# A change to a kernel

A Trainium2 kernel in raw Bass. Each change is traced through the code before it is run; then its result is given, and at the end why.

## The reference

~~~python
import numpy as np
import jax
import jax.numpy as jnp
def _softmax(x, axis=-1):
    return jax.nn.softmax(x, axis=axis)
def _gelu(x):
    return jax.nn.gelu(x, approximate=True)
def _silu(x):
    return jax.nn.silu(x)
def _sigmoid(x):
    return jax.nn.sigmoid(x)
def _layernorm(x, axis=-1, eps=1e-05):
    m = jnp.mean(x, axis=axis, keepdims=True)
    v = jnp.var(x, axis=axis, keepdims=True)
    return (x - m) / jnp.sqrt(v + eps)
def _scatter_add(tgt, idx, src, axis=0):
    return tgt.at[idx].add(src)
def _segment_sum(src, seg, n):
    return jax.ops.segment_sum(src, seg, n)
kernel_name = 'mk_recurrent_d1_jaxref_r8_d2db1f'
def setup_inputs(seed: int=0):
    np.random.seed(seed)
    _w = jnp.asarray
    def _L0_attn_setup():
        import jax, jax.numpy as jnp
        import numpy as np
        import math
        HIDDEN = 512
        NUM_HEADS = 32
        HEAD_DIM = HIDDEN // NUM_HEADS
        SCALE = 1.0 / HEAD_DIM
        def _alibi_slopes(n_heads: int) -> np.ndarray:
            cp2 = 2 ** math.floor(math.log2(n_heads))
            base = 2 ** (-2 ** (-(math.log2(cp2) - 3)))
            slopes = base ** np.arange(1, cp2 + 1, dtype=np.float32)
            if cp2 != n_heads:
                extra_base = 2 ** (-2 ** (-(math.log2(2 * cp2) - 3)))
                n_rem = min(cp2, n_heads - cp2)
                extra = extra_base ** np.arange(1, 1 + 2 * n_rem, 2, dtype=np.float32)
                slopes = np.concatenate([slopes, extra])
            return slopes.astype(np.float32)
        key = jax.random.key(seed)
        k1, k2, k3, k4, k5 = jax.random.split(key, 5)
        B, S = (2, 256)
        return {'hidden_states': jax.random.normal(k1, (B, S, HIDDEN), dtype=jnp.float32), 'w_attn': jax.random.normal(k2, (HIDDEN, 3 * HIDDEN), dtype=jnp.float32) * 0.02, 'b_attn': jnp.zeros((3 * HIDDEN,), dtype=jnp.float32), 'w_proj': jax.random.normal(k3, (HIDDEN, HIDDEN), dtype=jnp.float32) * 0.02, 'b_proj': jnp.zeros((HIDDEN,), dtype=jnp.float32)}
    _L0_attn_in = _L0_attn_setup()
    def _L0_ffn_setup():
        import jax, jax.numpy as jnp
        import numpy as np
        B, T, D_IN, D_OUT = (8, 256, 512, 512)
        N_LORAS, RANK = (16, 32)
        SCALING = 1.0
        key = jax.random.key(seed)
        ks = jax.random.split(key, 8)
        std = 1.0 / D_IN ** 0.5
        x = jax.random.normal(ks[0], (B, T, D_IN), dtype=jnp.float32)
        idx = jax.random.randint(ks[1], (B,), 0, N_LORAS)
        gate = jax.nn.one_hot(idx, N_LORAS, dtype=jnp.float32)
        kernel = jax.random.normal(ks[2], (D_IN, D_OUT), dtype=jnp.float32) * std
        bias = jnp.zeros((D_OUT,), dtype=jnp.float32)
        lora_A = jax.random.normal(ks[3], (N_LORAS, RANK, D_IN), dtype=jnp.float32) * std
        lora_B = jax.random.normal(ks[4], (N_LORAS, D_OUT, RANK), dtype=jnp.float32) * 0.01
        lora_A_shared = jax.random.normal(ks[5], (RANK, D_IN), dtype=jnp.float32) * std
        lora_B_shared = jax.random.normal(ks[6], (D_OUT, RANK), dtype=jnp.float32) * 0.01
        return {'x': x, 'gate': gate, 'kernel': kernel, 'bias': bias, 'lora_A': lora_A, 'lora_B': lora_B, 'lora_A_shared': lora_A_shared, 'lora_B_shared': lora_B_shared}
    _L0_ffn_in = _L0_ffn_setup()
    _d = {'L0_attn_hidden_states': _L0_attn_in['hidden_states'], 'L0_attn_w_attn': _L0_attn_in['w_attn'], 'L0_attn_b_attn': _L0_attn_in['b_attn'], 'L0_attn_w_proj': _L0_attn_in['w_proj'], 'L0_attn_b_proj': _L0_attn_in['b_proj'], 'L0_ffn_gate': _L0_ffn_in['gate'], 'L0_ffn_kernel': _L0_ffn_in['kernel'], 'L0_ffn_bias': _L0_ffn_in['bias'], 'L0_ffn_lora_A': _L0_ffn_in['lora_A'], 'L0_ffn_lora_B': _L0_ffn_in['lora_B'], 'L0_ffn_lora_A_shared': _L0_ffn_in['lora_A_shared'], 'L0_ffn_lora_B_shared': _L0_ffn_in['lora_B_shared']}
    _x0 = _d['L0_attn_hidden_states']
    _d['L0_attn_hidden_states'] = jax.random.normal(jax.random.fold_in(jax.random.key(seed), 1), (2, 1024, 512), dtype=_x0.dtype)
    del _x0
    return _d
def reference(L0_attn_hidden_states, L0_attn_w_attn, L0_attn_b_attn, L0_attn_w_proj, L0_attn_b_proj, L0_ffn_gate, L0_ffn_kernel, L0_ffn_bias, L0_ffn_lora_A, L0_ffn_lora_B, L0_ffn_lora_A_shared, L0_ffn_lora_B_shared):
    def _L0_attn_ref(hidden_states, w_attn, b_attn, w_proj, b_proj):
        import jax, jax.numpy as jnp
        import numpy as np
        import math
        HIDDEN = 512
        NUM_HEADS = 32
        HEAD_DIM = HIDDEN // NUM_HEADS
        SCALE = 1.0 / HEAD_DIM
        def _alibi_slopes(n_heads: int) -> np.ndarray:
            cp2 = 2 ** math.floor(math.log2(n_heads))
            base = 2 ** (-2 ** (-(math.log2(cp2) - 3)))
            slopes = base ** np.arange(1, cp2 + 1, dtype=np.float32)
            if cp2 != n_heads:
                extra_base = 2 ** (-2 ** (-(math.log2(2 * cp2) - 3)))
                n_rem = min(cp2, n_heads - cp2)
                extra = extra_base ** np.arange(1, 1 + 2 * n_rem, 2, dtype=np.float32)
                slopes = np.concatenate([slopes, extra])
            return slopes.astype(np.float32)
        B, S, _ = hidden_states.shape
        H, D = (NUM_HEADS, HEAD_DIM)
        qkv = hidden_states @ w_attn + b_attn
        q, k, v = jnp.split(qkv, 3, axis=-1)
        q = q.reshape(B, S, H, D)
        k = k.reshape(B, S, H, D)
        v = v.reshape(B, S, H, D)
        scores = jnp.einsum('bqhd,bkhd->bhqk', q, k) * SCALE
        slopes = jnp.asarray(_alibi_slopes(H))
        pos = jnp.arange(S)
        rel = pos[None, :] - pos[:, None]
        bias = slopes[:, None, None] * rel[None, :, :]
        causal = rel <= 0
        scores = jnp.where(causal[None, None], scores + bias[None], -jnp.inf)
        attn = jax.nn.softmax(scores, axis=-1)
        out = jnp.einsum('bhqk,bkhd->bqhd', attn, v).reshape(B, S, HIDDEN)
        return out @ w_proj + b_proj
    def _L0_ffn_ref(x, gate, kernel, bias, lora_A, lora_B, lora_A_shared, lora_B_shared):
        import jax, jax.numpy as jnp
        import numpy as np
        B, T, D_IN, D_OUT = (8, 256, 512, 512)
        N_LORAS, RANK = (16, 32)
        SCALING = 1.0
        base_out = jnp.matmul(x, kernel) + bias
        b = gate.shape[0]
        x_flat = x.reshape(b, -1, x.shape[-1])
        A_eff = jnp.einsum('bn,nri->bri', gate, lora_A)
        B_eff = jnp.einsum('bn,nor->bor', gate, lora_B)
        Ax = jnp.einsum('bri,bti->btr', A_eff, x_flat)
        delta_flat = jnp.einsum('bor,btr->bto', B_eff, Ax)
        Ax_s = jnp.einsum('ri,bti->btr', lora_A_shared, x_flat)
        delta_flat = delta_flat + jnp.einsum('or,btr->bto', lora_B_shared, Ax_s)
        delta = delta_flat.reshape(x.shape[:-1] + (kernel.shape[-1],))
        return base_out + (SCALING * delta).astype(base_out.dtype)
    x = L0_attn_hidden_states
    xn = _layernorm(x, axis=-1)
    s = _L0_attn_ref(xn, L0_attn_w_attn, L0_attn_b_attn, L0_attn_w_proj, L0_attn_b_proj)
    g = _silu(_L0_ffn_ref(xn, L0_ffn_gate, L0_ffn_kernel, L0_ffn_bias, L0_ffn_lora_A, L0_ffn_lora_B, L0_ffn_lora_A_shared, L0_ffn_lora_B_shared))
    x = x + s * g
    return x
_drawn_inputs = setup_inputs
def setup_inputs(seed=0):
    import zlib
    import numpy as np
    out = dict(_drawn_inputs(seed))
    spreads = {'L0_attn_b_attn': (0.0, 0.304), 'L0_attn_b_proj': (0.0, 0.1), 'L0_ffn_bias': (0.0, 2.0)}
    factors = {'L0_ffn_gate': 8.0,
     'L0_ffn_lora_A': 8.0,
     'L0_ffn_lora_B': 8.0,
     'L0_ffn_lora_A_shared': 29.329,
     'L0_ffn_lora_B_shared': 29.511,
     'L0_ffn_kernel': 8.0}
    for name, (base, spread) in spreads.items():
        noise = np.random.default_rng([zlib.crc32(name.encode()), seed]).standard_normal(out[name].shape)
        drawn = base * np.exp(spread * noise) if base else spread * noise
        out[name] = jnp.asarray(drawn.astype(out[name].dtype))
    for name, factor in factors.items():
        out[name] = (out[name] * factor).astype(out[name].dtype)
    return out
~~~

## The kernel

This version passes the check below. Parts that the changes do not touch are left out, as marked.

~~~python
from contextlib import ExitStack
import concourse.bass as bass
from concourse import mybir
F32 = mybir.dt.float32
BF16 = mybir.dt.bfloat16
F16 = mybir.dt.float16
I32 = mybir.dt.int32
ALU = mybir.AluOpType
AX = mybir.AxisListType
ACT = mybir.ActivationFunctionType
P = 128
BATCH, SEQ, HID = 2, 1024, 512
TOK = BATCH * SEQ
HEADS = 32
HD = HID // HEADS
KT = HID // P
HG = 4
DT_HEADS = P // HD
DTS = HEADS // DT_HEADS
STEPS = 4
CH = 512
CHUNKS = SEQ // CH
QT = SEQ // P
CT = CH // P
PIECES = 3
HALF = 64
PAIRS = HG // 2
PROD = 3 * HD
ALIBI0 = PROD
# ... lines 30 to 35 stand in the diff
NEGROWS = 16 * 2
NEG_UNIT = 2.0 ** 6
TWICE = {1.0: float.fromhex('0x1.0078p-7'), NEG_UNIT: float.fromhex('0x1.00a8p+41')}
QK_TOP = 2.0 ** 7
QK_CAP = 2.0
SCALE = 1.0 / HD
NEG = -3.0e38
EPS = 1e-5
HALVES = 2
PASSES = [(0, 0), (0, 1), (1, 0)]
X_SCALE = 2.0 ** 11
W_SCALE = 2.0 ** 14
# ... lines 48 to 50 left out
LORAS, RANK, GROUPS = 16, 32, 8
# ... lines 52 to 54 left out
UNITS = [(c, kb) for c in range(CHUNKS) for kb in range(CT * (c + 1))]
NU = len(UNITS)
SLOTS = 8
ROW = [t % 2 * (QT // 2) + t // 2 for t in range(QT)]
def slots(t, at):
    return ROW[t] * SLOTS + at
FILLS = [(((4, 0, 4),), slots(4, 0)), (((0, 0, 1), (2, 0, 3)), slots(0, 7)), (((5, 0, 4),), slots(5, 2)),
         (((1, 0, 2), (3, 0, 2)), slots(1, 6)), (((6, 0, 4),), slots(6, 3)), (((4, 4, 1), (6, 4, 3)), slots(4, 7)),
         (((7, 0, 4),), slots(7, 0)), (((3, 2, 2), (5, 4, 2)), slots(3, 6)), (((7, 4, 4),), slots(7, 4))]
MAXES = [(2 * pair + half, f) for pair in range(PAIRS) for f in range(len(FILLS)) for half in range(2)]
NM = len(MAXES)
PER_UNIT = NM // NU
HALF_U, HALF_M = NU // 2, NM // 2
RING = 3
QUARTER = CH // 2
PER_FFN = 4
FIRST_MAXES = [(0, i) for i in range(NM)] + [(1, i) for i in range(HALF_M)]
PARTS = [(1, range(DTS - 1)), (0, range(DTS)), (1, range(DTS - 1, DTS))]
NORMAL_AT = {0: (0, 0), 2: (0, 1), **{CT + n: at for n, at in enumerate([(0, 2), *((1, j) for j in range(DTS))])}}
LINKS = 3
NT = TOK // P
QK_AT = (3, 7)
# ... lines 77 to 82 stand in the diff
    return CH - max(0, kb - CT * c) * P
def diagonal(n):
    c, kb = UNITS[n]
    return kb >= CT * c
def maxes_of(n, near, far):
    if n < HALF_U:
        return [(1, HALF_M + PER_UNIT * n + i) for i in range(PER_UNIT)] if near else []
    return [(2, PER_UNIT * (n - HALF_U) + i) for i in range(PER_UNIT)] if far else []
def rows_of(half, n):
    return slice(half * HALF, half * HALF + n)
class Plan:
    def __init__(self, u, last):
        after = STEPS - 1 - u if last else STEPS
        self.near, self.far = after >= 1, after >= 2
        self.qk = after >= 3
        self.v = after >= 2
        self.neg = after >= 1
class Tally:
    def __init__(self, n=0):
        self.n = n
    def add(self, k=1):
        self.n += k
        return self.n
def attention_and_gate(nc, x, w_qk, w_v, b_qk, b_v, w_proj, b_proj, gate, w_ffn, b_ffn, lora_a, lora_b,
                       lora_as, lora_bs, ident_d, ident16_d, identb_d, mask_d, maskb_d, alibi_d, pick_d, ones_d, out):
    ctx = ExitStack()
    with ctx:
        def sb(name, shape, dt):
            return ctx.enter_context(nc.sbuf_tensor(name, shape, dt))
        def sem(name):
            return ctx.enter_context(nc.semaphore(name))
        sums_d = nc.dram_tensor("sums_d", [HEADS, TOK], F32, kind="Internal").ap()
        inv_d = nc.dram_tensor("inv_d", [HEADS, TOK], F32, kind="Internal").ap()
        alibi16_d = nc.dram_tensor("alibi16_d", [HEADS // HG, 2, PIECES, PAIRS * SEQ], F16, kind="Internal").ap()
        g_d = nc.dram_tensor("g_d", [TOK, HID], F32, kind="Internal").ap()
        xs = sb("xs", [P, HALVES, KT, TOK], F16)
        att = sb("att", [P, KT, TOK], F32)
        qks = [sb(f"qks{i}", [P, 2, PAIRS, SEQ], F16) for i in range(STEPS)]
        sc = [sb(f"sc{i}", [P, 2 * PAIRS, SEQ], F16) for i in range(STEPS)]
        va = [sb(f"va{b}", [P, QT, DT_HEADS, VC], F32) for b in range(BATCH)]
        probs = [sb(f"probs{i}", [P, HG, CH], F32) for i in range(3)]
        wqk = [sb(f"wqk{g}", [P, KT, P], F32) for g in range(2)]
        wv = sb("wv", [P, KT, P], F32)
        wqks = [sb(f"wqks{g}", [P, HALVES, KT, P], F16) for g in range(2)]
        wvs = sb("wvs", [P, HALVES, KT, P], F16)
# ... lines 128 to 138 left out
        ident16 = sb("ident16", [P, P], F16)
# ... lines 140 to 146 left out
        qk = sb("qk", [P, SEQ], F32)
        pieces = sb("pieces", [P, HALVES, SEQ], F16)
        raw = [sb(f"raw{c}", [P, CH], F32) for c in range(CHUNKS)]
        maskb = sb("maskb", [P, 2, P], BF16)
        ident = sb("ident", [P, P], F32)
        identb = sb("identb", [P, 2, P], BF16)
        junk = sb("junk", [P, 2, CH], BF16)
        tops = sb("tops", [P, HG * QT * SLOTS], F32)
        top = sb("top", [P, HG * QT], F32)
# ... lines 156 to 161 stand in the diff
        rstd = sb("rstd", [P, 4], F32)
        small = sb("small", [P, 352], F32)
        bfb = sb("bfb", [P, HID], F32)
        def pb(name, shape):
            return ctx.enter_context(nc.psum_tensor(name, shape, F32))
        fillp = [pb(f"fillp{i}", [P, CH]) for i in range(RING)]
        stp = [pb(f"stp{i}", [P, 2, CH]) for i in range(2)]
        accp = pb("accp", [P, CH])
        at_all = [accp[:, 0:2 * P], accp[:, 2 * P:4 * P]]
        ring = [stp[0][:, 0, :], stp[0][:, 1, :], stp[1][:, 0, :], stp[1][:, 1, :]]
# ... lines 172 to 206 left out
        s_misc = sem("s_misc")
        s_hi = sem("s_hi")
        s_v = sem("s_v")
        s_mid = sem("s_mid")
        s_bqk = sem("s_bqk")
        s_bscaled = sem("s_bscaled")
        s_alibi = sem("s_alibi")
# ... lines 214 to 219 stand in the diff
        s_neg = sem("s_neg")
        s_negT = sem("s_negT")
# ... lines 222 to 227 stand in the diff
        s_sums = sem("s_sums")
        s_inv = sem("s_inv")
        s_invst = sem("s_invst")
        s_invb = [sem(f"s_invb{p}") for p in range(len(PARTS))]
        s_am = sem("s_am")
        s_as = sem("s_as")
# ... lines 234 to 248 left out
        def q_of(u, half, rows, pair, lo, hi):
            return qks[u][rows_of(half, rows), 0, pair, lo:hi]
        def k_of(u, half, rows, pair, lo, hi):
            return qks[u][rows_of(half, rows), 1, pair, lo:hi]
        xin = [*probs, va[1][:, :, :, :].rearrange("p a b c -> p (a b c)").rearrange("p (t d) -> p t d", t=4)]
# ... lines 254 to 256 left out
        acat = att[:, 3, :].bitcast(F16).rearrange("p (a k g r) -> p a k g r", a=HALVES, k=KT, g=GROUPS)
        wfs = att[:, 1, :].bitcast(F16).rearrange("p (a k o) -> p a k o", a=HALVES, k=KT)
        watt = att[:, 0:3, :].rearrange("p a n -> p (a n)")
        step_tiles = [t[:, :, :, :].rearrange("p a b n -> p (a b) n") for t in qks]
        xp = [t.rearrange("p a b -> p (a b)").rearrange("p (a t d) -> p a t d", a=HALVES, t=4)
              for t in (sc[2][:, :, :], sc[3][:, :, :], step_tiles[2], step_tiles[3])]
        alibi_in = junk[:, :, :].rearrange("p a b -> p (a b)")[0:DTS * 2 * PIECES * HG, :]
        alibi_out = alibi_in.bitcast(F16)
# ... lines 265 to 269 left out
        wf = probs[0]
# ... lines 271 to 277 left out
        g_t = [probs[1 + i // 4][:, i % 4, :] for i in range(8)]
        invb = [[f32view(t)[:, j * SEQ:(j + 1) * SEQ] for t in pair for j in range(2)]
                for pair in ((sc[0], sc[1]), (sc[2], sc[3]))]
        wp = f32view(step_tiles[0]).rearrange("p (k o) -> p k o", k=KT)
        va_t = [t[:, :, :, :].rearrange("p a b c -> p (a b c)").rearrange("p (t d) -> p t d", t=4) for t in va]
        xt = [f32view(step_tiles[2]).rearrange("p (t d) -> p t d", t=4), probs[0], probs[1], probs[2]]
        gt = [va_t[0], va_t[1], *(f32view(t).rearrange("p (t d) -> p t d", t=4) for t in (step_tiles[1], step_tiles[3]))]
        y_t = [t[:, :, :].rearrange("p k n -> p (k n)") for t in (wqk[1], wv)]
        atp = xs
        wpp = [t.rearrange("p (k o) -> p k o", k=KT)
               for t in (pieces[:, 0:2, :].rearrange("p a n -> p (a n)"), qk[:, :].bitcast(F16))]
        flat = [t[:, :, :, :].rearrange("p a k n -> p (a k n)").bitcast(F32) for t in wqks]
        spare = wqk[0][:, :, :].rearrange("p k n -> p (k n)")
# ... lines 291 to 293 left out
        def dt_of(trip, ahead):
            return trip + ahead // STEPS
        def repeated(a, at, n):
            return bass.AP(tensor=a.tensor, offset=a.offset, ap=[*a.ap[:at], [0, n], *a.ap[at:]])
# ... lines 298 to 301 left out
        def _(sp):
            def load_x(i, lo, hi, sem):
                sp.dma_start(xin[i][:, lo:hi, :],
                             x[(4 * i + lo) * P:(4 * i + hi) * P, :].rearrange("(t p) d -> p t d", p=P)).then_inc(sem, 16)
            def load_wqk(g, dt):
                sp.dma_start(wqk[g][:, :, :], w_qk[bass.ds(dt * 2 + g, 1)].rearrange("g (k p) n -> p (g k) n", p=P))\
# ... lines 308 to 310 left out
            def load_wv(dt):
                sp.dma_start(wv[:, :, :], w_v.rearrange("(k p) n -> p k n", p=P)[:, :, bass.ds(dt * P, P)])\
# ... lines 313 to 343 left out
            for tile, src in ((identb, identb_d), (maskb, maskb_d)):
                for half in range(2):
                    sp.dma_start(tile[rows_of(half, HALF), :, :], src.rearrange("(e p) n -> p e n", p=HALF)).then_inc(s_const, 16)
            pieced = Tally()
            negs = Tally()
            vs = Tally()
            accs = Tally()
            def stack(trip, ahead):
                u = ahead % STEPS
                pieced.add()
                sp.wait_ge(s_lo, pieced.n * CHUNKS)
                for a, order in enumerate((Q_PIECES, K_PIECES)):
                    for r, piece in enumerate(order):
                        for half in range(2):
                            to, src = half * HALF + r * HD, a * 64
                            sp.dma_start(qks[u][to:to + HD, a, :, :],
                                         pieces[src + half:src + 64:2, piece, :]).then_inc(s_stack, 16)
                group = 2 * dt_of(trip, ahead) + u % 2
                for half in range(2):
                    to = half * HALF + ALIBI0
                    sp.dma_start(qks[u][to:to + PIECES, 1, :, :].rearrange("p h n -> p (h n)"),
                                 alibi16_d[bass.ds(group, 1), half].rearrange("g p n -> (g p) n")).then_inc(s_stack, 16)
            def neg_rows(trip, ahead):
                u = ahead % STEPS
                negs.add()
                sp.wait_ge(s_negT, negs.n)
                for half in range(2):
                    to, src = half * HALF + NEGMAX0, half * HALVES * PAIRS * QT
                    sp.dma_start(qks[u][to:to + HALVES, 0, :, :],
                                 negmaxT[src:src + HALVES * PAIRS * QT, :]).then_inc(s_negrows, 16)
            def store_raw(trip, u, c):
# ... lines 375 to 378 left out
                at = b * SEQ + c * CH
                sp.dma_start(att[g * 64:(g + 1) * 64, bass.ds(dt, 1), at:at + CH],
                             raw[c][0:P:2, :]).then_inc(s_raw[c], 16)
                sp.dma_start(sums_d[bass.ds(dt * DT_HEADS + g * HG, HG), at:at + CH],
                             raw[c][1:P:VC, :]).then_inc(s_raw[c], 16)
            sp.wait_ge(s_unit, 1)
            for half in range(2):
                sp.dma_start(alibi16_d[:, half].rearrange("g a (h n) -> g a h n", h=PAIRS),
                             alibi_out[half:DTS * 2 * PIECES * HG:2, :]).then_inc(s_alibi, 16)
            sp.wait_ge(s_alibi, 48)
            sp.wait_ge(s_ones, 2)
            stack(0, 0)
            sp.wait_ge(s_le, 12)
            for g in range(GROUPS):
                sp.dma_start(bcat[g // 4][0:RANK, g % 4, :], beff[(g % 4) * RANK:(g % 4 + 1) * RANK, g // 4, :])\
                  .then_inc(s_bcat, 16)
            for t in bcat:
# ... lines 396 to 401 stand in the diff
            for c in range(CHUNKS):
                sp.sem_inc(s_raw[c], 32)
            def step(trip, u, last):
                plan = Plan(u, last)
                if not last and u < 2:
                    load_wqk(u, dt_of(trip, STEPS))
                if not last and u == 2:
                    sp.wait_ge(s_v, vs.n)
                    load_wv(dt_of(trip, STEPS))
# ... lines 411 to 415 left out
                if plan.qk:
                    stack(trip, u + 3)
            for trip in range(DTS - 1):
                for u in range(STEPS):
# ... lines 420 to 425 left out
            def sums_in(p, steps):
                for c in range(CHUNKS):
                    sp.wait_ge(s_raw[c], 32 * (1 + STEPS * (DTS - 1) + steps))
# ... lines 429 to 439 left out
            def load_xg(i):
                rows = slice(i * 4 * P, (i + 1) * 4 * P)
                sp.dma_start(xt[i][:, :, :], x[rows, :].rearrange("(t p) d -> p t d", p=P)).then_inc(s_xg[i], 16)
                sp.dma_start(gt[i][:, :, :], g_d[rows, :].rearrange("(t p) d -> p t d", p=P)).then_inc(s_xg[i], 16)
            for u in range(STEPS):
# ... lines 445 to 476 left out
        def _(pe):
            def transposes(i):
                for t in range(4):
# ... lines 480 to 483 left out
                    for a in range(HALVES):
                        for k in range(KT):
                            o = (a * KT + k) * P
                            m = pe.transpose(ring[n % 4].bitcast(F16)[:, o:o + P], xp[i][:, a, t, k * P:(k + 1) * P],
# ... lines 488 to 495 left out
            def lora_prep(between):
                uses = Tally()
# ... lines 498 to 523 left out
                for half in range(2):
                    if half == 1:
                        between()
                    b = bank()
                    if half == 0:
                        pe.wait_ge(s_le, KT)
                    for k in range(KT):
                        m = pe.matmul(b[:, :], gsel[:, k * 256 + half * P:k * 256 + (half + 1) * P], lbT[:, k, :],
                                      start=(k == 0), stop=(k == KT - 1))
                    m.then_inc(s_lp, 1)
            qks, vs, negTs = Tally(), Tally(), Tally()
            splits = Tally()
            stacked = Tally()
            maxed = Tally()
            negd = Tally()
            negrows = Tally()
# ... lines 540 to 545 stand in the diff
                    before, count = users[-RING]
                    pe.wait_ge(before, count)
                banks.append(len(users) % RING)
                users.append((freed, tally.add()))
                return fillp[banks[-1]]
            at_part = []
            def misc_bank(first, freed, tally):
# ... lines 553 to 555 left out
            def qk_part(trip, ahead, lo, n, k, then=None):
                u = ahead % STEPS
                g, b = u % 2, u // 2
                bank = misc_bank(k == 0, s_hi, qks)
                if k == 0 and lo == 0 and b == 0:
                    splits.add()
                    pe.wait_ge(s_wlo, splits.n)
                for wa, xa in PASSES:
                    m = pe.matmul(bank[:, 0:n], wqks[g][:, wa, k, :],
                                  xs[:, xa, k, b * SEQ + lo:b * SEQ + lo + n],
# ... lines 566 to 569 left out
            def v_part(trip, b, tt, t, of):
# ... lines 571 to 574 left out
                for k in range(KT):
                    for wa, xa in PASSES:
                        m = pe.matmul(bank[:, t * P:(t + 1) * P],
                                      xs[:, xa, k, (b * QT + tt + t) * P:(b * QT + tt + t + 1) * P], wvs[:, wa, k, :],
# ... lines 579 to 582 left out
            def max_part(trip, ahead, i):
                u = ahead % STEPS
                h, f = MAXES[i]
                half, pair = h % 2, h // 2
# ... lines 587 to 589 left out
                to, at = next_bank(max_banks, s_mx_free, maxed), 0
                runs, _ = FILLS[f]
                for t, first, segments in runs:
                    w = segments * P
                    own = first + segments - 1 == t
                    m = pe.matmul(to[:, at:at + w], q_of(u, half, ROWS_MAX, pair, t * P, (t + 1) * P),
                                  k_of(u, half, ROWS_MAX, pair, first * P, first * P + w), start=True,
                                  stop=not own)
                    at += w
                    if own:
                        rows = rows_of(half, HALF)
                        for e in range(2):
                            lo = at - P + e * HALF
                            m = pe.matmul(to[:, lo:lo + HALF], maskb[rows, e, :], identb[rows, e, e * HALF:(e + 1) * HALF],
                                          start=False, stop=(e == 1))
                m.then_inc(s_mx, 1)
            def neg_part(trip):
                bank = misc_bank(True, s_negT, negTs)
                negd.add()
                pe.wait_ge(s_neg, negd.n)
                m = pe.matmul(bank[0:HALVES * HG * QT, 0:P],
                              negmax[:, :, :, :].rearrange("p a b t -> p (a b t)"),
                              ident16[:, :], start=True, stop=True)
                m.then_inc(s_misc, 1)
            def score_part(trip, u, n, pair):
                first = 1 - MAXES[maxed.n % NM - 1][0] % 2
# ... lines 616 to 635 stand in the diff
                c, kb = UNITS[n]
# ... lines 637 to 643 stand in the diff
                for h in range(HG):
                    m = pe.matmul(accp[VC * h:VC * (h + 1), CH - w:CH], va[b][:, kb, g * HG + h, :],
                                  probs[(exps.n // 2 - 1) % 3][:, h, 0:w], start=(kb == 0),
                                  stop=(n == NU - 1 or UNITS[n + 1][0] != c))
                m.then_inc(s_pv, 1)
            pe.wait_ge(s_ident, 32)
            def qk_all(ahead, c):
                for k in range(KT):
                    qk_part(0, ahead, c * CH, CH, k)
            def v_all(half):
                for t in range(4):
                    v_part(0, 0, 4 * half, t, 4)
# ... lines 656 to 689 left out
            for i in range(NT):
# ... lines 691 to 706 left out
                if i in QK_AT:
                    qk_all(2, QK_AT.index(i))
# ... lines 709 to 712 left out
            for pair in range(2):
                pe.wait_ge(s_z, NT - 2 + 2 * pair)
                score_part(0, 0, 0, pair)
            def fill(trip, u, n, plan, part):
                what, *at = FILL.get(n, ("",))
                if what == "qk" and plan.qk and part < 2:
                    for k in range(KT // 2 * part, KT // 2 * (part + 1)):
                        qk_part(trip, u + 3, at[0] * QUARTER, QUARTER, k)
                if what == "v" and plan.v and part < 2:
                    v_part(trip, (u // 2 + 1) % 2, 4 * (u % 2) + 2 * at[0], part, 2)
                if what == "neg" and plan.neg and part == 2:
                    neg_part(trip)
            def step(trip, u, last):
                plan = Plan(u, last)
                for n in range(NU):
                    todo = maxes_of(n, plan.near, plan.far)
                    for pair in range(2):
                        if n < NU - 1:
                            score_part(trip, u, n + 1, pair)
                        elif plan.neg:
                            score_part(trip, (u + 1) % STEPS, 0, pair)
# ... lines 734 to 741 left out
                    if last and u == 2 and n == HALF_U:
                        at_all.append(next_bank(scale_banks, s_wpp, Tally()))
                        in_row(1, 2)
                    if last and u == 2 and n == HALF_U + 1:
                        on_all(1, 2)
            for trip in range(DTS - 1):
                for u in range(STEPS):
                    step(trip, u, False)
            for u in range(STEPS):
                step(DTS - 1, u, True)
            pe.wait_ge(s_exp, 2 + pairs.n)
# ... lines 753 to 767 left out
        def _(act):
# ... lines 769 to 775 left out
            scalings = Tally()
# ... lines 777 to 783 left out
            def transposed(i):
                for t in range(4):
                    n = 4 * i + t
                    act.wait_ge(s_xt, n + 1)
                    act.activation(xs[:, :, :, n * P:(n + 1) * P].rearrange("p a k n -> p (a k) n"),
                                   ring[n % 4].bitcast(F16).rearrange("p (b m) -> p b m", m=P), ACT.Copy)\
                       .then_inc(s_xte, 1)
            miscs = Tally()
            stacked = Tally()
            pairs = Tally()
            used = Tally()
            negs = Tally()
# ... lines 796 to 799 left out
            def qk_out(trip, ahead, lo, n):
                g = ahead % 2
                if lo == 0 and stacked.n:
                    act.wait_ge(s_stack, stacked.n)
                bank = misc_full(trip)
                act.activation(qk[:, lo:lo + n], bank[:, 0:n], ACT.Identity, bias=bqk[g][:, 0:1], scale=qk_back[:, 0:1])\
                   .then_inc(s_hi, 1)
                if lo + n == SEQ:
# ... lines 808 to 812 left out
            def neg_out(trip):
# ... lines 814 to 816 left out
                act.activation(negmaxT[:, :], bank[0:HALVES * HG * QT, 0:P], ACT.Copy).then_inc(s_negT, 1)
                negs.add(NEGROWS)
            wloads = [Tally(), Tally()]
            bscales = Tally()
            vloads = Tally()
            def wqk_out(trip, g):
                wloads[g].add(32)
                weights_out(trip, wqks[g], wqk[g], scale[:, 1:2], s_w[g], wloads[g].n)
# ... lines 825 to 828 left out
            def wv_out(trip):
                vloads.add(16)
                weights_out(trip, wvs, wv, scale[:, 1:2], s_wv, vloads.n)
# ... lines 832 to 843 left out
            qk_out(0, 0, 0, CH)
            roots(3)
            transposed(2)
            qk_out(0, 0, CH, CH)
# ... lines 848 to 853 left out
            for c in range(CHUNKS):
                qk_out(0, 1, c * CH, CH)
            for i in range(4):
                act.wait_ge(s_ax, i + 1)
                act.activation(axT[0:RC, i * CH:(i + 1) * CH], ring[i][0:RC, :], ACT.Identity,
                               scale=ratio[0:RC, :]).then_inc(s_axe, 1)
            act.sem_inc(s_exp, 2)
            for i in range(NT):
                if i in QK_AT:
                    qk_out(0, 2, QK_AT.index(i) * CH, CH)
# ... lines 864 to 871 left out
            def empty(trip, u, n, plan):
                what, *at = EMPTY.get(n, ("",))
                if what == "qk" and plan.qk:
                    qk_out(trip, u + 3, at[0] * QUARTER, QUARTER)
                if what == "neg" and plan.neg:
                    neg_out(trip)
                if what == "v" and plan.v:
                    v_out(trip, (u // 2 + 1) % 2, 4 * (u % 2) + 2 * at[0], 2)
            def step(trip, u, last):
                plan = Plan(u, last)
                for n in range(NU):
                    w = width(n)
                    buf = probs[used.n % 3]
                    act.wait_ge(s_pv, used.n + 1)
                    for pair in range(2):
                        i = pairs.n
                        pairs.add()
                        act.wait_ge(s_scores, pairs.n)
                        act.activation(buf[:, 2 * pair:2 * pair + 2, 0:w], stp[i % 2][:, :, 0:w], ACT.Exp,
                                       scale=exp_scale[:, 0:1]).then_inc(s_exp, 1)
                        if pair == 0:
# ... lines 893 to 896 left out
                    if n == WEIGHTS_AT and not last and u < 2:
                        wqk_out(trip, u)
                    if n == WEIGHTS_AT and not last and u == 2:
# ... lines 900 to 908 left out
        def _(dve):
# ... lines 910 to 940 left out
            def scales(lo, hi, then=None):
                e, r = power[:, lo:hi], inverse_p[:, lo:hi]
                dve.tensor_scalar(bound[:, lo:hi], bound[:, lo:hi], SMALLEST, None, ALU.max).then_inc(s_large, 1)
                link_large()
                dve.tensor_scalar(e.bitcast(I32), bound[:, lo:hi].bitcast(I32), EXPONENT, None, ALU.bitwise_and)\
# ... lines 946 to 953 left out
                dve.tensor_scalar(back[:, lo:hi], e, 1 / (W_SCALE * X_SCALE), None, ALU.mult)
                last = dve.tensor_scalar(scale[:, lo:hi], r, W_SCALE, None, ALU.mult)
                if then is None:
                    last.then_inc(s_scale, 1)
                else:
                    last.then_inc(s_large, 1)
                    link_large()
                    then()
            for i in range(4):
# ... lines 963 to 976 left out
                for t in range(4):
                    dve.tensor_scalar(xin[i][:, t, :], xin[i][:, t, :], meanvar[:, t, 0:1], rstd[:, t:t + 1],
                                      ALU.subtract, ALU.mult).then_inc(s_xn, 1)
# ... lines 980 to 982 left out
                if i == 1:
                    for part, (lo, hi) in enumerate(((0, 4 * SEQ), (4 * SEQ, 6 * SEQ))):
                        dve.wait_ge(s_watt[part], 16)
                        largest_to(part, watt[:, lo:hi])
# ... lines 987 to 1029 left out
            dve.tensor_tensor(gsel.rearrange("p (g r) -> p g r", r=RANK), repeated(pick, 1, KT * GROUPS),
                              repeated(gatep, 2, RANK), ALU.mult).then_inc(s_gsel, 1)
            uses = Tally()
# ... lines 1033 to 1036 left out
            def pieces_of(to_hi, to_lo, what, hi_again):
                dve.tensor_scalar(to_hi, what, scale[:, 3:4], None, ALU.mult).then_inc(s_large, 1)
                link_large()
                return dve.scalar_tensor_tensor(out=to_lo, in0=what, scalar=scale[:, 3:4], in1=hi_again,
                                                op0=ALU.mult, op1=ALU.subtract)
# ... lines 1042 to 1044 left out
            for it in range(KT):
                own = acat[:, :, it, :, 0:RANK]
                pieces_of(own[:, 0], own[:, 1], bank()[:, 0:256].rearrange("p (g r) -> p g r", g=GROUPS), own[:, 0])\
# ... lines 1048 to 1050 left out
            for k in range(KT):
                shared = acat[:, :, k, :, RANK:RC]
                m = pieces_of(shared[:, 0], shared[:, 1], repeated(b[:, k * RANK:(k + 1) * RANK], 1, GROUPS), shared[:, 0])
            m.then_inc(s_le, 1)
            for half in range(2):
                dve.tensor_copy(beff[:, half, :], bank()[:, :]).then_inc(s_le, 1)
            maxed = Tally()
            links = Tally()
            negs = Tally()
            pvs = Tally()
            rawd = Tally()
            def max_part(trip, i):
# ... lines 1063 to 1066 left out
                at = (h % 2 * PAIRS + h // 2) * QT * SLOTS + FILLS[f][1]
                dve.tensor_reduce(tops[:, at:at + CT], bank[:, :].rearrange("p (s n) -> p s n", n=P), AX.X, ALU.max)\
                   .then_inc(s_mx_free, 1)
            def neg_part(trip, link):
                if link == 0:
# ... lines 1072 to 1075 left out
                    rows = tops[:, :].rearrange("p (h r t s) -> p h r t s", h=HG, r=2, s=SLOTS)
                    for r in range(2):
                        ins = dve.tensor_reduce(top[:, :].rearrange("p (h t r) -> p h t r", h=HG, r=2)[:, :, :, r],
                                                rows[:, :, r], AX.X, ALU.max)
                else:
                    dve.wait_ge(s_top, links.n)
                both = [t[:, :].rearrange("p (a b) -> p a b", a=2) for t in (top,)]\
                    + [negmax[:, :, a * PAIRS:(a + 1) * PAIRS, :].rearrange("p a b c -> p a (b c)") for a in range(HALVES)]
# ... lines 1084 to 1088 left out
                else:
                    dve.scalar_tensor_tensor(out=both[2], in0=both[0], scalar=-1 / NEG_UNIT, in1=both[1],
                                             op0=ALU.mult, op1=ALU.subtract).then_inc(s_neg, 1)
# ... lines 1092 to 1122 left out
            def step(trip, u, last):
                plan = Plan(u, last)
                for n in range(NU):
# ... lines 1126 to 1134 left out
                    if last and u == 1 and n == HALF_U:
                        inverse(0)
                    if last and u == 2 and n == HALF_U:
# ... lines 1138 to 1140 left out
                    if last and u == 2 and n == HALF_U + 1:
                        split_proj()
                    if last and u == 2 and n == HALF_U // 2:
                        dve.wait_ge(s_wp, 16)
                        largest_to(0, wp.rearrange("p k o -> p (k o)"))
                    if last and u == 3 and n in NORMAL_AT:
                        normalise(*NORMAL_AT[n])
                acc_out(trip, 1)
            def split_proj():
# ... lines 1150 to 1157 left out
                whole, hi, lo = (t.rearrange("p k o -> p (k o)") for t in (wp, *wpp))
                dve.scalar_tensor_tensor(out=lo, in0=whole, scalar=scale[:, 5:6], in1=hi,
                                         op0=ALU.mult, op1=ALU.subtract).then_inc(s_wpp, 1)
# ... lines 1161 to 1163 left out
            normals = Tally()
            def normalise(p, j):
# ... lines 1166 to 1168 left out
                t, hi = (a[..., dt, b * SEQ:(b + 1) * SEQ] for a in (att[:, :, :], atp[:, 0]))
# ... lines 1170 to 1173 left out
                if p < 2:
                    dve.wait_ge(s_as, normals.n)
                    dve.tensor_copy(hi, t).then_inc(s_athi, 1)
            for trip in range(DTS - 1):
                for u in range(STEPS):
                    step(trip, u, False)
            for u in range(STEPS):
# ... lines 1181 to 1183 left out
            for i in range(NT):
                if i == 3:
                    normalise(2, 0)
                    dt, part = DTS - 1, slice(SEQ, 2 * SEQ)
                    dve.wait_ge(s_lasthi, 1)
                    dve.tensor_tensor(atp[:, 1, dt, part], att[:, dt, part], atp[:, 0, dt, part], ALU.subtract)\
                       .then_inc(s_last, 1)
                dve.wait_ge(s_op, i + 1)
                y, last = y_t[i % 2], xt[i // 4][:, i % 4, :]
                dve.scalar_tensor_tensor(out=y, in0=ring[i % 4], scalar=back_proj[:, 0:1], in1=bfb[:, :],
                                         op0=ALU.mult, op1=ALU.add).then_inc(s_y, 1)
                dve.wait_ge(s_y, i + 1)
                dve.wait_ge(s_xg[i // 4], 32)
                dve.tensor_tensor(y, y, gt[i // 4][:, i % 4, :], ALU.mult).then_inc(s_yg, 1)
                dve.wait_ge(s_yg, i + 1)
                dve.tensor_tensor(last, y, last, ALU.add).then_inc(s_res, 1)
        @block.gpsimd
# ... lines 1201 to 1215 stand in the diff
                    pool.wait_ge(s_xhi, 4 * i + t + 1)
                    pool.tensor_tensor(xp[i][:, 1, t, :], xin[i][:, t, :], xp[i][:, 0, t, :], ALU.subtract)\
                        .then_inc(s_xlo, 1)
            def weights_split(trip, pieces_t, whole):
                his.add()
                pool.wait_ge(s_whi, his.n)
                flat = [t.rearrange("p k n -> p (k n)") for t in (whole[:, :, :], pieces_t[:, 0], pieces_t[:, 1])]
                pool.tensor_tensor(flat[2], flat[0], flat[1], ALU.subtract).then_inc(s_wlo, 1)
            def constant_rows(u):
# ... lines 1225 to 1230 stand in the diff
            constant_rows(1)
            weights_split(0, wqks[0], wqk[0])
            weights_split(0, wvs, wv)
# ... lines 1234 to 1253 stand in the diff
            for u in range(STEPS):
                step(DTS - 1, u, True)
            count = 0
            for b, dts in PARTS[:2]:
                for dt in dts:
                    count += 1
                    pool.wait_ge(s_athi, count)
                    part = slice(b * SEQ, (b + 1) * SEQ)
                    pool.tensor_tensor(atp[:, 1, dt, part], att[:, dt, part], atp[:, 0, dt, part], ALU.subtract)\
# ... lines 1263 to 1266 left out
def _constants():
# ... lines 1268 to 1270 left out
    mask = np.zeros((P, CH), np.float32)
    mask[:, CH - P:] = np.where(np.arange(P)[None, :] > np.arange(P)[:, None], np.float32(NEG), np.float32(0))
    maskb = np.where(np.arange(P)[:, None] > np.arange(P)[None, :], np.float32(-1e30), np.float32(0)).astype(bf)
# ... lines 1274 to 1276 left out
    for _ in range(PIECES):
        part = term.astype(bf)
        parts.append(part)
        term = term - part.astype(np.float32)
    alibi = np.stack(parts, 1).reshape(HEADS // HG, HG, PIECES, SEQ).transpose(0, 2, 1, 3)
    pick = np.tile(np.eye(RANK, dtype=np.float32), (P // RANK, 1))
    return {"c_ident": ident, "c_ident16": ident.astype(np.float16), "c_identb": ident.astype(bf), "c_mask": mask, "c_maskb": maskb,
            "c_alibi": np.ascontiguousarray(alibi.reshape(HEADS // HG, PIECES, HG * SEQ)), "c_pick": pick, "c_ones": np.ones((2 * PIECES, HG, SEQ), bf)}
def _by_group(w, b):
    import numpy as np
    w = w.reshape(HID, 3, HEADS // HG, HG, HD)
    b = b.reshape(3, HEADS // HG, HG, HD)
    return {"w_qk": np.ascontiguousarray(w[:, :2].transpose(2, 0, 1, 4, 3).reshape(HEADS // HG, HID, P)),
            "b_qk": np.ascontiguousarray(b[:2].transpose(1, 0, 3, 2).reshape(HEADS // HG, P)),
# ... lines 1291 to 1310 left out
~~~

## The check

Each version is built for the chip and then run in the instruction-level simulator with its race detector on. The run must end, and the outputs must be finite and agree with the reference within bounds. A version can fail by a data race, a semaphore race, a deadlock, NaN or inf, wrong values, a read of memory that it has not written, or a refusal by the build. The simulator fills memory that was never written with NaN and refuses most reads of bytes that still belong to an earlier tile.

## Change 1, to the kernel above

~~~diff
--- before.py
+++ after.py
@@ -30,6 +30,10 @@
 NEGMAX0 = PROD + PIECES
 ROWS_MAX = NEGMAX0
 ROWS_ALL = NEGMAX0 + 2
+STAIR = 16
+STAIRS = P // STAIR - 1
+ROWS_DIAGONAL = ROWS_ALL + STAIRS
+STAIR_TOP = 2.0 ** 15
 Q_PIECES = [0, 0, 1]
 K_PIECES = [0, 1, 0]
 STACKED = 16 * 2 * (2 * len(Q_PIECES) + 1)
@@ -77,6 +81,7 @@
 NEG_AT = -(-NM // PER_FFN)
 FILL = {0: ("qk", 0), 2: ("qk", 1), 4: ("qk", 2), 6: ("qk", 3), 7: ("neg",), 8: ("v", 0), 10: ("v", 1)}
 WEIGHTS_AT = 2
+SPLIT_AT = (3, 7)
 EMPTY = {n + 1: what for n, what in FILL.items()}
 def width(n):
     c, kb = UNITS[n]
@@ -156,6 +161,7 @@
         negmax = sb("negmax", [P, 2, HALVES * PAIRS, QT], F16)
         negmaxT = sb("negmaxT", [HALVES * HG * QT, P], F16)
         bv = sb("bv", [P, KT], F32)
+        stairs = sb("stairs", [STAIRS, 2, P], F16)
         stats = sb("stats", [P, 4, 6], F32)
         meanvar = sb("meanvar", [P, 4, 2], F32)
         std = sb("std", [P, 4], F32)
@@ -214,6 +220,8 @@
         s_unit = sem("s_unit")
         s_lo = sem("s_lo")
         s_stack = sem("s_stack")
+        s_stairs = sem("s_stairs")
+        s_stairst = sem("s_stairst")
         s_mx = sem("s_mx")
         s_mx_free = sem("s_mx_free")
         s_top = sem("s_top")
@@ -222,6 +230,7 @@
         s_negrows = sem("s_negrows")
         s_scores = sem("s_scores")
         s_exp = sem("s_exp")
+        s_causal = sem("s_causal")
         s_pv = sem("s_pv")
         s_acc_free = sem("s_acc_free")
         s_raw = [sem(f"s_raw{c}") for c in range(CHUNKS)]
@@ -396,6 +405,13 @@
                 sp.dma_start(t[RANK:RC, :, :], repeated(lbsT, 1, 4)).then_inc(s_bcat, 16)
             sp.wait_ge(s_ones, 2 * STEPS)
             stack(0, 1)
+            sp.wait_ge(s_stairs, 5)
+            for t in qks:
+                for half in range(2):
+                    to = half * HALF + ROWS_ALL
+                    for a in range(2):
+                        sp.dma_start(t[to:to + STAIRS, a, :, :].rearrange("p h (b n) -> p (h b) n", n=P),
+                                     repeated(stairs[:, a, :], 1, PAIRS * QT)).then_inc(s_stairst, 16)
             stack(0, 2)
             neg_rows(0, 0)
             vs.add(2)
@@ -540,6 +556,7 @@
             pairs = Tally()
             chunks = Tally()
             exps = Tally()
+            causal = Tally()
             users = []
             def next_bank(banks, freed, tally):
                 if len(users) >= RING:
@@ -616,20 +633,17 @@
                 halves = (first, 1 - first)
                 c, kb = UNITS[n]
                 w = width(n)
+                if pairs.n == 0:
+                    pe.wait_ge(s_stairst, 16 * STEPS * 2 * 2)
                 if n == 0 and pair == 0:
                     negrows.add(NEGROWS)
                     pe.wait_ge(s_negrows, negrows.n)
                 pe.wait_ge(s_exp, pairs.n + 1)
-                for j in halves:
-                    m = pe.matmul(stp[pairs.n % 2][:, j, 0:w], k_of(u, j, ROWS_ALL, pair, kb * P, (kb + 1) * P),
-                                  q_of(u, j, ROWS_ALL, pair, (c + 1) * CH - w, (c + 1) * CH), start=True,
-                                  stop=not diagonal(n))
-                if diagonal(n):
-                    for e in range(2):
-                        for j in halves:
-                            rows = rows_of(j, HALF)
-                            m = pe.matmul(stp[pairs.n % 2][:, j, 0:P], identb[rows, e, :], maskb[rows, e, :],
-                                          start=False, stop=(e == 1))
+                lo, own = (c + 1) * CH - w, P if diagonal(n) else 0
+                for rows, x0, x1 in (ROWS_DIAGONAL, 0, own), (ROWS_ALL, own, w):
+                    for j in halves if x0 < x1 else ():
+                        m = pe.matmul(stp[pairs.n % 2][:, j, x0:x1], k_of(u, j, rows, pair, kb * P, (kb + 1) * P),
+                                      q_of(u, j, rows, pair, lo + x0, lo + x1), start=True, stop=True)
                 m.then_inc(s_scores, 1)
                 pairs.add()
             def pv_part(trip, u, n):
@@ -637,7 +651,10 @@
                 w = width(n)
                 g, b = u % 2, u // 2
                 exps.add(2)
-                pe.wait_ge(s_exp, exps.n + 2)
+                if diagonal(n):
+                    pe.wait_ge(s_causal, causal.add())
+                else:
+                    pe.wait_ge(s_exp, exps.n + 2)
                 if kb == 0:
                     chunks.add()
                     pe.wait_ge(s_acc_free, chunks.n)
@@ -1201,15 +1218,22 @@
         def _(pool):
             hi = Tally()
             mids = Tally()
-            def split(trip, fills):
-                for c in range(CHUNKS):
-                    part = slice(c * CH, (c + 1) * CH)
-                    hi.add(fills)
-                    pool.wait_ge(s_hi, hi.n)
-                    pool.tensor_copy(pieces[:, 0, part], qk[:, part]).then_inc(s_mid, 1)
-                    mids.add()
-                    pool.wait_ge(s_mid, mids.n)
-                    pool.tensor_tensor(pieces[:, 1, part], qk[:, part], pieces[:, 0, part], ALU.subtract).then_inc(s_lo, 1)
+            def split(c, fills):
+                part = slice(c * CH, (c + 1) * CH)
+                hi.add(fills)
+                pool.wait_ge(s_hi, hi.n)
+                pool.tensor_copy(pieces[:, 0, part], qk[:, part]).then_inc(s_mid, 1)
+                mids.add()
+                pool.wait_ge(s_mid, mids.n)
+                pool.tensor_tensor(pieces[:, 1, part], qk[:, part], pieces[:, 0, part], ALU.subtract).then_inc(s_lo, 1)
+            exps = Tally()
+            def keep_causal(n):
+                at = probs[exps.n // 2 % 3][:, :, 0:P]
+                exps.add(2)
+                if diagonal(n):
+                    pool.wait_ge(s_exp, exps.n + 2)
+                    pool.affine_select(at, at, [[0, HG], [1, P]], ALU.is_ge, 0.0, base=0, channel_multiplier=-1)\
+                        .then_inc(s_causal, 1)
             his = Tally()
             def last_pieces(i):
                 for t in range(4):
@@ -1225,6 +1249,16 @@
                 for a, value in enumerate((1.0, NEG_UNIT)):
                     words = qks[u][:, a, :, :].rearrange("p h n -> p (h n)").bitcast(F32)
                     pool.memset(words, TWICE[value]).then_inc(s_ones, 1)
+            def stairs_of():
+                pool.memset(stairs[:, 0, :], -STAIR_TOP).then_inc(s_stairs, 1)
+                pool.memset(stairs[:, 1, :], STAIR_TOP).then_inc(s_stairs, 1)
+                pool.wait_ge(s_stairs, 2)
+                for a in range(2):
+                    pool.affine_select(stairs[:, a, :], stairs[:, a, :], [[-1, P]], ALU.is_ge, 0.0,
+                                       base=(1 + a) * STAIR - 1, channel_multiplier=STAIR).then_inc(s_stairs, 1)
+                pool.wait_ge(s_stairs, 4)
+                pool.affine_select(stairs[:, 1, :], stairs[:, 1, :], [[1, P]], ALU.is_ge, 0.0, base=-STAIR,
+                                   channel_multiplier=-STAIR).then_inc(s_stairs, 1)
             last_pieces(0)
             last_pieces(1)
             constant_rows(0)
@@ -1234,20 +1268,26 @@
             weights_split(0, wqks[1], wqk[1])
             last_pieces(2)
             last_pieces(3)
-            split(0, 1)
+            for c in range(CHUNKS):
+                split(c, 1)
             weights_split(0, wfs, wf)
+            stairs_of()
             pool.wait_ge(s_xt, NT)
             constant_rows(2)
             constant_rows(3)
-            split(0, 1)
-            split(0, 1)
+            for c in range(CHUNKS):
+                split(c, 1)
+            for c in range(CHUNKS):
+                split(c, 1)
             def step(trip, u, last):
-                if not last and u < 2:
-                    weights_split(trip, wqks[u], wqk[u])
-                if not last and u == 2:
-                    weights_split(trip, wvs, wv)
-                if Plan(u, last).qk:
-                    split(trip, 2)
+                for n in range(NU):
+                    keep_causal(n)
+                    if n == SPLIT_AT[0] and not last and u < 2:
+                        weights_split(trip, wqks[u], wqk[u])
+                    if n == SPLIT_AT[0] and not last and u == 2:
+                        weights_split(trip, wvs, wv)
+                    if n in SPLIT_AT and Plan(u, last).qk:
+                        split(SPLIT_AT.index(n), 2)
             for trip in range(DTS - 1):
                 for u in range(STEPS):
                     step(trip, u, False)
~~~

### Trace

1. The hunks, in order.
   - Constants: `STAIR`=16, `STAIRS`=7, `ROWS_DIAGONAL`, `STAIR_TOP`=2^15.
   - `SPLIT_AT = (3, 7)`.
   - A new SBUF tile `stairs` [7, 2, 128] F16.
   - New semaphores `s_stairs`, `s_stairst`, `s_causal`.
   - SP: a wait on `s_stairs` and 16 DMAs into `qks[0..3]`, incrementing `s_stairst`.
   - PE: a tally `causal`. `score_part` loses the `identb`/`maskb` matmuls and splits its columns. `pv_part` waits on `s_causal` for diagonal units.
   - Pool: `split` takes one chunk; `keep_causal` and `stairs_of` are new; `step` walks over n.

2. Partition ranges. `PROD`=48, `NEGMAX0`=51, `ROWS_ALL`=53, `ROWS_DIAGONAL`=60. Half 0 uses partitions 0..59 and half 1 uses 64..123, both inside their `HALF`=64. Does anything rewrite rows 53..59 after the stairs land? `stack` writes r*16 up to 47 plus 48..50, and `neg_rows` writes 51..52. `constant_rows` writes all partitions, but SP passes `sp.wait_ge(s_ones, 2 * STEPS)` = 8 first, which is all four calls with two increments each. No printed write replaces rows 53..59 before the last scores.

3. Contents of `stairs`. With keep-where-affine-value>=0:
   - Plane 0 has value -i+16p+15, so -2^15 stays where query block i//16 <= p.
   - Plane 1 keeps i <= 16p+31, then i >= 16p+16, so +2^15 stays only in key block p+1.
   - The sum over p for key block K and query block Q is one term at p=K-1, nonzero when K-1 >= Q, that is K > Q. Its value is -2^30.

   Every other term is 0 times a finite value. 2^15 fits F16. Plane 0 goes to index 0, which is `q_of`, and plane 1 to index 1, which is `k_of`. The sides are right.

4. Ordering in `stairs_of`. Two memsets bring the count to 2 and `pool.wait_ge(s_stairs, 2)` needs both. Two selects bring it to 4, then a wait, then the last to 5. SP waits for 5, the whole total, so no other increment can meet any of these waits. The 7 partitions all belong to Q7 core 0, and the waits cover the read-after-write anyway.

5. The stairs DMA. The destination `t[to:to+7, a, :, :]` becomes [7, 16, 128], since h has stride 1024 = 8*128 and merges with b. The source `repeated(stairs[:, a, :], 1, 16)` is [[row,7],[0,16],[1,128]]. The shapes agree. The Trainium skill's DMA page allows a repeated source and requires partitions in dim 0 only; both hold. Sixteen DMAs give 256, and PE waits for 16*4*2*2 = 256, the total. Concurrent `max_part` reads stop at partition 50 or 114, so they share no bytes.

6. Can SP stall for ever at `s_stairs`? Pool issues `stairs_of` before `constant_rows(2)`, and SP has already waited for the ones after it. `stairs_of` itself waits only on its own increments. PE's wait sits at `pairs.n == 0`, after the transposes and LoRA work that Pool and SP need. Closed.

7. Score columns. Unit 0: w=512, lo=0, own=128, so columns 0..127 take 60 rows and 128..511 take 53. Unit 3: w=128, and the second entry has x0=x1=128 and is skipped. Unit 4 (c=1, kb=0): own=0, so the first is skipped and `m` comes from the second. Unit 8 (kb=4): w=512, lo=512=kb*128. Unit 11: lo=896=7*128.

   Two `start=True` matmuls hit one bank. Does the second destroy the first? The PSUM page says `first_mm` clears bits and not data, and nothing accumulates afterwards. Each j has its own bank, so row tiles 0 and 64 never share one. `m.then_inc(s_scores, 1)` is on the last matmul, and matmuls complete in program order.

8. The remaining triangle inside each 16x16 block is removed after the exponential. Could the exponential overflow there? The largest ALiBi slope is 2^-0.25 = 0.84, giving at most about 12.6 above the row's own position. The weights of 0.02 over 512 inputs and a bias spread of 0.304 give q and k near 0.55, so the scaled dot product differs by far less than 10. exp stays finite. The fully masked blocks get -2^30 times `exp_scale`. With pieces held near `QK_TOP`=128, the factor is about 1/16/2^14 or more, hence at most about -4000: exp gives 0. The lines setting `exp_scale` are left out, but this margin is wide.

9. `keep_causal`. The tile is keys by (head, query) with value q-p, kept when q >= p, which is causal since column 0 is query kb*128. The operand is F32 in SBUF with partitions in dim 0, and Pool touches no PSUM. Unit m uses `probs[m % 3]`; PE reads `(exps.n // 2 - 1) % 3` after adding 2, the same m%3, and ACT writes `used.n % 3`. Pool waits for 2+2(m+1), which includes the initial `act.sem_inc(s_exp, 2)`: m=0 waits for 4, both exps done.

10. `pv_part`. Diagonals are units 0..3 and 8..11, eight per step in both tallies. PE waits 1, 2, ... with `causal.add()`, matching the order of Pool's increments. Columns 128.. were written by ACT and reach PE through `s_exp` to Pool to `s_causal`. Does ACT overwrite a buffer Pool still edits? ACT waits on `s_pv`, which the PV matmul raises only after `s_causal`. Closed. The dropped `s_exp` wait protected nothing else: `score_part` has its own `pe.wait_ge(s_exp, pairs.n + 1)` for `stp`.

11. Deadlock through Pool's new order. At n=3, Pool releases `causal` for unit 3, then `weights_split` needs ACT's work at `WEIGHTS_AT`=2, and `split(0, 2)` needs quarters 0 and 1, emptied at n=1 and n=3. The PE fills for those are at n=0 and 2, needing from Pool at most the selects of units already issued and a `weights_split` of the step before. At n=7, `split(1, 2)` needs the outputs of n=5 and 7, while units 4..7 need no select. Unit 8's select follows, and ACT reaches it without waiting for Pool. ACT's `s_stack` wait for quarter 0 comes at n=1 of the next step, after Pool's n=7. Step u=2 splits `wvs` at n=3 and the v fill is at n=8. No cycle appears in the printed lines.

12. The last trip: splits happen only at u=0, as `Plan.qk` says. Pool's `s_athi` subtractions now start after unit 11's select of u=3. Does DVE's `normalise` need them? It waits on `s_as` and then raises `s_athi`. The producer of `s_as` and the consumer of Pool's result are left out; the printed PE step loop uses neither. `wpp` reuses `pieces` and `qk` at u=2, after the final split and `stack` have fed the maxima.

13. Space: `stairs` adds 512 bytes per partition. Printed tiles, taking `VC`=32: the six large groups give 172032, weights 12288, the rest 21296, together 205616 bytes of about 212992. Several declarations are left out, so the total cannot be formed. It stays a residual risk.

14. Weighing: the riskiest access is Pool's in-place edit of `probs` between ACT's write and PE's read. `pool.wait_ge(s_exp, exps.n + 2)` and `pe.wait_ge(s_causal, causal.add())` close it on both sides. No certain fault was found. What remains is SBUF space and the hidden tail waits. The forecast is a pass.

Verdict before the run: it passes the check (chance of passing: 82 in 100).

### Result

The version passed the check. It also gave the right result on a Trainium2 chip.

## Why change 1 passed

A near version produced NaN or inf:

~~~text
NonfiniteError: dt.float32@stp0_set:[[1024, 128], [1, 1024]]_acted has 256 nonfinite elements, 0.1953125%
~~~

From that version to this one (the hunks that bear on the fault; 2 others are left out):

~~~diff
--- before.py
+++ after.py
@@ -31,4 +31,8 @@
 ROWS_MAX = NEGMAX0
 ROWS_ALL = NEGMAX0 + 2
+STAIR = 16
+STAIRS = P // STAIR - 1
+ROWS_DIAGONAL = ROWS_ALL + STAIRS
+STAIR_TOP = 2.0 ** 15
 Q_PIECES = [0, 0, 1]
 K_PIECES = [0, 1, 0]
@@ -399,4 +406,11 @@
             sp.wait_ge(s_ones, 2 * STEPS)
             stack(0, 1)
+            sp.wait_ge(s_stairs, 5)
+            for t in qks:
+                for half in range(2):
+                    to = half * HALF + ROWS_ALL
+                    for a in range(2):
+                        sp.dma_start(t[to:to + STAIRS, a, :, :].rearrange("p h (b n) -> p (h b) n", n=P),
+                                     repeated(stairs[:, a, :], 1, PAIRS * QT)).then_inc(s_stairst, 16)
             stack(0, 2)
             neg_rows(0, 0)
@@ -620,11 +634,15 @@
                 c, kb = UNITS[n]
                 w = width(n)
+                if pairs.n == 0:
+                    pe.wait_ge(s_stairst, 16 * STEPS * 2 * 2)
                 if n == 0 and pair == 0:
                     negrows.add(NEGROWS)
                     pe.wait_ge(s_negrows, negrows.n)
                 pe.wait_ge(s_exp, pairs.n + 1)
-                for j in halves:
-                    m = pe.matmul(stp[pairs.n % 2][:, j, 0:w], k_of(u, j, ROWS_ALL, pair, kb * P, (kb + 1) * P),
-                                  q_of(u, j, ROWS_ALL, pair, (c + 1) * CH - w, (c + 1) * CH), start=True, stop=True)
+                lo, own = (c + 1) * CH - w, P if diagonal(n) else 0
+                for rows, x0, x1 in (ROWS_DIAGONAL, 0, own), (ROWS_ALL, own, w):
+                    for j in halves if x0 < x1 else ():
+                        m = pe.matmul(stp[pairs.n % 2][:, j, x0:x1], k_of(u, j, rows, pair, kb * P, (kb + 1) * P),
+                                      q_of(u, j, rows, pair, lo + x0, lo + x1), start=True, stop=True)
                 m.then_inc(s_scores, 1)
                 pairs.add()
@@ -1232,4 +1250,14 @@
                     words = qks[u][:, a, :, :].rearrange("p h n -> p (h n)").bitcast(F32)
                     pool.memset(words, TWICE[value]).then_inc(s_ones, 1)
+            def stairs_of():
+                pool.memset(stairs[:, 0, :], -STAIR_TOP).then_inc(s_stairs, 1)
+                pool.memset(stairs[:, 1, :], STAIR_TOP).then_inc(s_stairs, 1)
+                pool.wait_ge(s_stairs, 2)
+                for a in range(2):
+                    pool.affine_select(stairs[:, a, :], stairs[:, a, :], [[-1, P]], ALU.is_ge, 0.0,
+                                       base=(1 + a) * STAIR - 1, channel_multiplier=STAIR).then_inc(s_stairs, 1)
+                pool.wait_ge(s_stairs, 4)
+                pool.affine_select(stairs[:, 1, :], stairs[:, 1, :], [[1, P]], ALU.is_ge, 0.0, base=-STAIR,
+                                   channel_multiplier=-STAIR).then_inc(s_stairs, 1)
             last_pieces(0)
             last_pieces(1)
@@ -1244,4 +1272,5 @@
                 split(c, 1)
             weights_split(0, wfs, wf)
+            stairs_of()
             pool.wait_ge(s_xt, NT)
             constant_rows(2)
~~~

The riskiest place is the exponential, which now runs before the causal cut. `max_part` still masks the diagonal, so the subtracted maximum covers allowed keys only, while a key ahead of its query gets a positive ALiBi term. The first slope is 2^-0.25 = 0.841, so a key 127 ahead adds 106.8. Float32 exp overflows near 88.7 (arithmetic, not from a skill page).

The near version scored the whole diagonal tile with `ROWS_ALL`. Its message names `stp0_set` `_acted` with 256 nonfinite elements, so the exp result of a score tile is already bad. Ignoring q·k, slope 0.841 overflows from distance 106 (22·23/2 = 253 elements) and slope 0.707 from 126 (3 elements). That makes 256, matching the message; the split between heads is likely, not shown.

`(ROWS_DIAGONAL, 0, own)` adds seven stair rows worth -2^30 wherever the key block of 16 lies after the query block. What stays uncut is at most 15 ahead, a term of 12.6, which `affine_select` then zeroes. `affine_select` alone came too late for the simulator's finiteness check. Whether the near version's final output would be right on a chip was not run.

The trace in hindsight. The forecast was right. Step 8 decided it, with step 3: the block rule K > Q and the bound 12.6 are exactly what the near version lacked, though the trace never worked out the 106.8 that the stairs prevent.

Step 13 is false where it says "together 205616 bytes": that sum of printed tiles omits `stairs`; with its 512 bytes the rest is 21808 and the total 206128. The pass settles that the kernel fits and that the hidden tail waits of step 12 do not deadlock in the simulator. The chip run gave the right result as well. Step 8's factor "1/16/2^14" was a guess, since the lines setting `exp_scale` are left out; step 13's `VC`=32 was assumed too.

To carry over. When a causal mask moves from before an exponential to after it, compute the largest exponent among the elements still unmasked, positional bias included, against a maximum taken over allowed keys only, and compare it with the float32 overflow point.
